# A change to a kernel

A Trainium2 kernel in raw Bass. Each change is traced through the code before it is run; then its result is given, and at the end why.

## The inputs

From the reference program:

~~~python
kernel_name = 'mk_conv_attn_hybrid_d4_conv_nchw512_r4_b388df'
~~~

The reference program's inputs, by name, type and shape:

~~~text
x: float32 [16, 128, 16, 16]
L0_conv_wq_r: float32 [128]
L0_conv_wv_r: float32 [64, 128]
L0_conv_w_up: float32 [128, 64]
L0_conv_wq_l: float32 [64, 128]
L0_conv_wv_l: float32 [64, 128]
L1_conv_W_fc: float32 [384, 128]
L1_conv_b_fc: float32 [384]
L1_conv_W_last: float32 [128, 128]
L1_conv_b_last: float32 [128]
L2_attn_Wq: float32 [128, 128]
L2_attn_Wk: float32 [128, 128]
L2_attn_Wv: float32 [128, 128]
L2_attn_Wo: float32 [128, 128]
L2_ffn_gate_weight: float32 [16, 128]
L2_ffn_w1: float32 [16, 512, 128]
L2_ffn_w2: float32 [16, 128, 512]
L3_attn_Wq: float32 [128, 128]
L3_attn_Wk: float32 [128, 128]
L3_attn_Wv: float32 [128, 128]
L3_attn_Wo: float32 [128, 128]
L3_attn_bo: float32 [128]
L3_ffn_Ws: float32 [128, 8]
L3_ffn_bs: float32 [8]
L3_ffn_W1: float32 [8, 128, 512]
L3_ffn_b1: float32 [8, 512]
L3_ffn_W2: float32 [8, 512, 128]
L3_ffn_b2: float32 [8, 128]
~~~

## The kernel

This version passes the check below. Parts that the changes do not touch are left out, as marked.

~~~python
import concourse.bass as bass
from concourse import mybir
from contextlib import ExitStack, contextmanager
FP32 = mybir.dt.float32
FP32R = mybir.dt.float32r
BF16 = mybir.dt.bfloat16
INT32 = mybir.dt.int32
UINT32 = mybir.dt.uint32
ALU = mybir.AluOpType
ACT = mybir.ActivationFunctionType
AX = mybir.AxisListType
C = 128
IMAGES, N = 16, 256
TOKENS = IMAGES * N
TILES = TOKENS // 128
H, D = 8, 16
# ... lines 17 to 19 left out
F = 512
# ... lines 21 to 24 left out
MASKED = -1e30
# ... lines 26 to 33 left out
        def sb(n, shape, dt=FP32):
            return ctx.enter_context(nc.sbuf_tensor(f"{name}_{n}", shape, dt))
        def sem(n):
            taken.append(ctx.enter_context(nc.semaphore(f"{name}_{n}")))
            return taken[-1]
# ... lines 39 to 51 left out
def spatial_gate(nc, x, x_in, w, xf, tokens, consts, ps):
    with stage(nc, "gate") as (sb, sem):
# ... lines 54 to 59 left out
        prob = sb("prob", [128, 2, 2, N])
# ... lines 61 to 83 left out
        prob_ready = sem("prob_ready")
# ... lines 85 to 99 left out
        with nc.Block() as block:
            @block.tensor
            def _(pe):
# ... lines 103 to 114 left out
                for m in range(IMAGES // 2):
                    pe.wait_ge(xn_ready, 2 * m + 2)
                    if m >= 2:
                        pe.wait_ge(prob_ready, m - 1)
# ... lines 119 to 131 left out
                nc.tensor.transpose(ps[0:C2, 4, 0:IMAGES], q_small[:], consts["ident"][0:IMAGES, 0:IMAGES])\
# ... lines 133 to 158 left out
            def _(act):
                act.wait_ge(var_ready, 1)
                nc.scalar.activation(square, dev, ACT.Sqrt).then_inc(std_ready, 1)
                for m in range(IMAGES // 2):
# ... lines 163 to 165 left out
                    for a in range(2):
                        b = 2 * m + a
                        last = nc.scalar.activation(prob[:, m % 2, a, :], ps[:, 1 + m % 2, a * N:(a + 1) * N], ACT.Exp,
                                                    bias=peak[:, b:b + 1], accum_out=total[:, b:b + 1])
                    last.then_inc(prob_ready, 1)
# ... lines 171 to 173 left out
                nc.scalar.activation(q_exp[:], ps[0:IMAGES, 3, 0:C2], ACT.Exp, bias=q_one[:, 0:1],
                                     accum_out=q_one[:, 1:2]).then_inc(small_on_act, 1)
# ... lines 176 to 194 left out
            def _(pool):
                for m in range(IMAGES // 2):
                    pool.wait_ge(prob_ready, m + 1)
                    if m >= 2:
                        pool.wait_ge(pooled_part, m - 1)
                    nc.gpsimd.tensor_tensor(weighted[:, m % 2], prob[:, m % 2], xn[:, 2 * m:2 * m + 2, :],
                                            ALU.mult).then_inc(weighted_ready, 1)
                for m in range(IMAGES // 2):
# ... lines 203 to 206 left out
                    nc.gpsimd.tensor_tensor(out[:, m % 2, :], gated[:, m % 2].rearrange("p a n -> p (a n)"),
                                            x[:, 2 * m:2 * m + 2, :].rearrange("p b n -> p (b n)"),
                                            ALU.add).then_inc(out_ready, 1)
            @block.vector
            def _(dve):
# ... lines 212 to 217 left out
                for b in range(IMAGES):
                    if b % 4 == 0:
                        dve.wait_ge(x_in[b // 4], 16)
                    last = nc.vector.bn_stats(stats[:, b, :], x[:, b, :])
                last.then_inc(stats_ready, 1)
# ... lines 223 to 226 left out
                last = nc.vector.tensor_tensor(dev, even, odd, ALU.subtract)
                last.then_inc(mean_ready, 1)
# ... lines 229 to 238 left out
                nc.vector.tensor_tensor(spread, spread, square, ALU.add).then_inc(spread_ready, 1)
                dve.wait_ge(grouped, 2)
                nc.vector.tensor_scalar(dev, ps[:, 0, 0:IMAGES], 1.0 / N, GN_EPS, ALU.mult,
                                        ALU.add).then_inc(var_ready, 1)
                dve.wait_ge(std_ready, 1)
                link(nc.vector.reciprocal(rstd, square))
                for b in range(IMAGES):
                    nc.vector.tensor_scalar(xn[:, b, :], x[:, b, :], group_mean[:, b:b + 1], rstd[:, b:b + 1],
                                            ALU.subtract, ALU.mult).then_inc(xn_ready, 1)
                for m in range(IMAGES // 2 + 2):
                    if m < IMAGES // 2:
                        dve.wait_ge(logits_ready, m + 1)
                        nc.vector.tensor_reduce(out=peak[:, 2 * m:2 * m + 2],
                                                in_=ps[:, 1 + m % 2, :].rearrange("p (b n) -> p b n", b=2),
                                                axis=AX.X, op=ALU.max, negate=True).then_inc(peak_ready, 1)
                    if m >= 2:
                        dve.wait_ge(weighted_ready, m - 1)
                        nc.vector.tensor_reduce(out=pooled[:, 2 * m - 4:2 * m - 2], in_=weighted[:, (m - 2) % 2],
                                                axis=AX.X, op=ALU.add).then_inc(pooled_part, 1)
                dve.wait_ge(prob_ready, IMAGES // 2)
                dve.wait_ge(pooled_part, IMAGES // 2)
                link(nc.vector.reciprocal(peak, total))
                nc.vector.tensor_tensor(pooled, pooled, peak, ALU.mult).then_inc(pooled_ready, 1)
# ... lines 262 to 265 left out
                nc.vector.tensor_tensor(summed, summed, gate, ALU.mult).then_inc(small_on_dve, 1)
                dve.wait_ge(small_on_pe, 3)
                nc.vector.tensor_reduce(out=q_one[:, 0:1], in_=ps[0:IMAGES, 3, 0:C2], axis=AX.X, op=ALU.max,
                                        negate=True).then_inc(small_on_dve, 1)
                dve.wait_ge(small_on_act, 2)
                link(nc.vector.reciprocal(q_one[:, 2:3], q_one[:, 1:2]))
                nc.vector.tensor_scalar(q_small[:], q_exp[:], q_one[:, 2:3], None, ALU.mult).then_inc(small_on_dve, 1)
# ... lines 273 to 283 left out
                for m in range(IMAGES // 2):
# ... lines 285 to 287 left out
                    for a in range(2):
                        b = 2 * m + a
                        last = nc.vector.scalar_tensor_tensor(out=gated[:, m % 2, a, :], in0=xn[:, b, :],
                                                              scalar=gate[:, b:b + 1], in1=place[:, m % 2, a, :],
                                                              op0=ALU.mult, op1=ALU.mult)
                    last.then_inc(gated_ready, 1)
                    for b in (2 * m + 4, 2 * m + 5):
                        if b < IMAGES:
# ... lines 296 to 304 stand in the diff
        full = None if softmax else sb("full", [128, 2, N])
        high = sb("high", [128, 2, 2, N], FP32R)
# ... lines 307 to 313 stand in the diff
        normedT = sb("normedT", [128, 2, 128])
        if softmax:
            negmax = sb("negmax", [128, 2, 2, 4])
            parts = sb("parts", [128, 2, 2, 2, 64], FP32R)
            maxT = sb("maxT", [128, 2, N], FP32R)
# ... lines 319 to 328 left out
        zeros_set = sem("zeros_set")
# ... lines 330 to 332 left out
        high_max = sem("high_max")
        parts_ready = sem("parts_ready")
        max_turned = sem("max_turned")
# ... lines 336 to 341 stand in the diff
        recip_ready = sem("recip_ready")
        normed_ready = sem("normed_ready")
        normed_turned = sem("normed_turned")
        normedT_ready = sem("normedT_ready")
        out_projected = sem("out_projected")
        tokens_ready = sem("tokens_ready")
        SCORE, KEY_SCORE, HEADS, MISC = 2, 4, 6, 7
        VALUES, OUTPUT = (MISC, MISC) if softmax else (2, 3)
# ... lines 350 to 355 stand in the diff
                step(2 * i + 1, 1)
                step(2 * i + 2, 0)
            for n in range(IMAGES - 1, IMAGES + 2):
                step(n, n % 2)
        AT = {
            "softmax": {
                "project": 1, "high": 1, "low": 2, "spread": (4, 5, 5, 7), "queries": (4, 6), "keys": (5, 7),
# ... lines 363 to 376 left out
        def runs(n):
            return not isinstance(n, int) or 0 <= n < IMAGES
        def after(n, images):
            return not isinstance(n, int) or n >= images
        def lagging(n, u, k):
            return (n, u, k - LAG) if k >= LAG else (n - 1, 1 - u, k + H - LAG)
        with nc.Block() as block:
            @block.gpsimd
            def _(pool):
                if softmax:
                    nc.gpsimd.memset(parts[:].bitcast(FP32), 0.0).then_inc(zeros_set, 1)
                nc.gpsimd.memset(vaug[:], 0.0).then_inc(zeros_set, 1)
                pool.wait_ge(zeros_set, 2 if softmax else 1)
                nc.gpsimd.memset(vaug[:, :, :, :, 16:17], 1.0).then_inc(zeros_set, 1)
                if o_bias is not None:
                    for t in range(0, TILES, 8):
# ... lines 393 to 398 stand in the diff
                    at = n * N if isinstance(n, int) else sp.snap(n * N)
                    if after(n, 2):
                        sp.wait_ge(v_projected, n - 1)
                    sp.dma_start(xs[:, u, :], src[:, bass.ds(at, N)]).then_inc(xs_ready[u], 16)
# ... lines 403 to 408 left out
            def _(pe):
# ... lines 410 to 447 left out
                def score(n, u, k):
# ... lines 449 to 456 left out
                        pe.wait_ge(max_ready, 1)
                    if k in (2, 4, 5, 6):
                        pe.wait_ge(max_ready, 8 * n + {2: 2, 4: 3, 5: 4, 6: 6}[k])
# ... lines 460 to 470 stand in the diff
                    if g == 0:
                        pe.wait_ge(max_ready, 8 * n + 5)
                    elif not isinstance(n, int) or n < IMAGES - 1:
                        pe.wait_ge(max_ready, 8 * n + 9)
                    for a in range(2):
                        mm = nc.tensor.transpose(ps[:, SCORE + max_bank[g], a * 128:(a + 1) * 128],
                                                 parts[:, g, a].bitcast(FP32).rearrange("p r h -> p (r h)"), ident[:])
                    mm.then_inc(max_turned, 1)
                def key_score(n, u, k):
                    stacks(n, k)
                    if softmax and k % 4 == 0:
                        pe.wait_ge(maxT_ready, 2 * n + k // 4 + 1)
                    if after(n, 1) or k >= 2:
                        pe.wait_ge(prob_ready, 8 * n + k - 1)
# ... lines 485 to 516 stand in the diff
                    if softmax:
                        pe.wait_ge(vaug_ready, IMAGES if isinstance(n, int) and n == IMAGES - 1 else n + 2)
                        if after(n, 1):
# ... lines 520 to 544 left out
                def step(n, u):
                    for k in range(H):
                        if softmax and runs(n):
                            score(n, u, k)
                        if not softmax and runs(lagging(n, u, k)[0]):
                            key_score(*lagging(n, u, k))
                        if k == AT["project_v"] and runs(n - 1):
                            project_v(n - 1, 1 - u)
                        if k == 1 and softmax and runs(n - 1):
                            turn_max(n - 1, 1)
                        if k == AT["project"] and runs(n + 1):
                            project(n + 1, 1 - u)
                        if k == AT["turn_heads"] and runs(n - 2):
                            turn_heads(n - 2)
                        if k == AT["weigh"][0] and runs(n - 1):
                            weigh(n - 1, 1 - u, 0)
                        if k == AT["turn_normed"] and runs(n - 2):
                            turn_normed(n - 2)
                        if k == 5 and softmax and runs(n):
                            turn_max(n, 0)
                        if k == AT["project_out"] and runs(n - 2):
                            project_out(n - 2)
                        if k == AT["weigh"][1] and runs(n - 1):
                            weigh(n - 1, 1 - u, 1)
                        for i in range(4):
                            if k == AT["spread"][i] and runs(n + 1):
                                spread_out(n + 1, 1 - u, i)
                        if softmax and runs(lagging(n, u, k)[0]):
                            key_score(*lagging(n, u, k))
                steps(pe, step)
            @block.scalar
            def _(act):
                def round_high(n, u):
                    act.wait_ge(qk_projected if softmax else full_ready, n + 1)
                    if after(n, 2):
                        act.wait_ge(spread, 4 * n - 4)
                    if q_bias is not None:
                        for i in range(2):
                            last = nc.scalar.activation(high[:, u, i, :], ps[:, u, i * N:(i + 1) * N], ACT.Identity,
                                                        bias=q_bias[:, i:i + 1])
                    elif softmax:
                        last = nc.scalar.activation(high[:, u].rearrange("p i n -> p (i n)"), ps[:, u, :], ACT.Copy)
                    else:
                        last = nc.scalar.activation(high[:, u], full[:], ACT.Copy)
                    last.then_inc(high_ready, 1)
# ... lines 590 to 601 left out
                def take_max(n, g):
# ... lines 603 to 605 left out
                    nc.scalar.activation(maxT[:, g, :], ps[:, SCORE + max_bank[g], 0:N],
                                         ACT.Copy).then_inc(maxT_ready, 1)
                def exponential(n, u, k):
# ... lines 609 to 615 stand in the diff
                    if after(n, 1):
                        act.wait_ge(heads_turned, n)
                    nc.scalar.activation(heads[:].rearrange("p g a n -> p (g a n)"), ps[:, HEADS, :],
# ... lines 619 to 630 left out
                def step(n, u):
                    for k in range(H):
                        if k == 1 and softmax and runs(n - 1):
                            take_max(n - 1, 1)
                        if k == AT["high"] and runs(n + 1):
                            round_high(n + 1, 1 - u)
                        if k == 5 and softmax and runs(n):
                            take_max(n, 0)
                        if k == AT["take_normed"] and runs(n - 2):
                            take_normed(n - 2)
                        if softmax and runs(lagging(n, u, k)[0]):
                            exponential(*lagging(n, u, k))
                        for g in range(2):
                            if k == AT["queries"][g] and not softmax and runs(n + 1):
                                take_queries(n + 1, 1 - u, g)
                            if k == AT["keys"][g] and runs(n + 1):
                                take_keys(n + 1, 1 - u, g)
                        if k == AT["take_heads"] and runs(n - 1):
                            take_heads(n - 1)
                steps(act, step)
            @block.vector
            def _(dve):
                def evacuate(n, u):
# ... lines 654 to 656 left out
                    nc.vector.tensor_scalar(full[:].rearrange("p g n -> p (g n)"), ps[:, u, :],
                                            0.0, LINEAR_EPS, ALU.max, ALU.add).then_inc(full_ready, 1)
                def find_low(n, u):
# ... lines 660 to 662 left out
                    if q_bias is not None:
                        for i in range(2):
                            last = nc.vector.scalar_tensor_tensor(
                                out=low[:, u, i, :], in0=ps[:, u, i * N:(i + 1) * N], scalar=q_bias[:, i:i + 1],
                                in1=high[:, u, i, :].bitcast(FP32), op0=ALU.add, op1=ALU.subtract)
                    else:
                        whole = ps[:, u, :] if softmax else full[:].rearrange("p g n -> p (g n)")
                        last = nc.vector.tensor_tensor(low[:, u].rearrange("p i n -> p (i n)"), whole,
                                                       high[:, u].bitcast(FP32).rearrange("p i n -> p (i n)"),
                                                       ALU.subtract)
                    last.then_inc(low_ready, 1)
# ... lines 674 to 679 left out
                def take_values(n, u):
                    dve.wait_ge(v_projected, n + 1)
                    if not after(n, 1):
                        dve.wait_ge(zeros_set, 3 if softmax else 2)
                    if after(n, 2):
                        dve.wait_ge(weighted, 2 * n - 2)
                    for a in range(2):
                        out = vaug[:, u, a, :, 0:16]
                        got = ps[:, VALUES, a * 128:(a + 1) * 128].rearrange("p (h d) -> p h d", d=D)
                        if v_bias is None:
                            last = nc.vector.tensor_copy(out, got)
                        else:
                            last = nc.vector.tensor_tensor(out, got, v_bias[:].rearrange("p (h d) -> p h d", d=D),
                                                           ALU.add)
                    last.then_inc(vaug_ready, 1)
                def maximum(n, k):
                    dve.wait_ge(scored, 8 * n + k + 1)
                    bank, g, h = ps[:, SCORE + score_bank[k], :], k // 4, k % 4
                    if mode == "softmax":
                        last = nc.vector.tensor_reduce(out=negmax[:, g, :, h],
# ... lines 700 to 708 stand in the diff
                    if not after(n, 1):
                        dve.wait_ge(zeros_set, 1)
# ... lines 711 to 720 stand in the diff
                        dve.wait_ge(weighted, 2 * n + k // 4 - 1)
                    nc.vector.tensor_tensor(prob[:, k, :], ps[:, KEY_SCORE + k % 2, 0:WIDE],
                                            mask["keep"][:], ALU.mult).then_inc(prob_ready, 1)
                def normalise(n):
# ... lines 725 to 731 left out
                    for a in range(2):
                        nc.vector.tensor_tensor(
                            normed[:, a], turned[:, :, a, :, 0:16],
                            recip[:, :, a, :, None].to_broadcast([128, 2, 4, 16]), ALU.mult).then_inc(normed_ready, 1)
                def add_out(n):
# ... lines 737 to 739 left out
                    at = tokens[:, bass.ds(2 * n, 2), :]
                    nc.vector.tensor_tensor(at, at, ps[:, OUTPUT, 0:N].rearrange("p (a c) -> p a c", a=2),
                                            ALU.add).then_inc(tokens_ready, 1)
# ... lines 743 to 748 left out
                def step(n, u):
                    for k in range(H):
                        if softmax and runs(n):
                            maximum(n, k)
                            if k % 4 == 3:
                                split_max(n, k // 4)
                        if not softmax and runs(lagging(n, u, k)[0]):
                            causal(*lagging(n, u, k))
                        if k == AT["project"] and not softmax and runs(n + 1):
                            evacuate(n + 1, 1 - u)
                        if k == AT["values"] and runs(n - 1):
                            take_values(n - 1, 1 - u)
                        if k == AT["low"] and runs(n + 1):
                            find_low(n + 1, 1 - u)
                        if k == AT["normalise"] and runs(n - 2):
                            normalise(n - 2)
                        for g in range(2):
                            if k == AT["queries"][g] and softmax and runs(n + 1):
                                take_queries(n + 1, 1 - u, g)
                        if k == AT["add_out"] and runs(n - 2):
                            add_out(n - 2)
                steps(dve, step)
def layer_norm(nc, name, tokens, normed, xf, ident, ps, gate=None):
    CHUNK = 8 if gate is None else 4
    CHUNKS = TILES // CHUNK
    with stage(nc, name) as (sb, sem):
# ... lines 775 to 785 left out
        with nc.Block() as block:
            @block.vector
            def _(dve):
                link = link_on(dve, chained)
                def measure(c):
                    for t in range(c * CHUNK, (c + 1) * CHUNK):
                        last = nc.vector.bn_stats(stats[:, t, :], tokens[:, t, :])
                    last.then_inc(stats_ready, 1)
                def variance(c):
                    dve.wait_ge(stats_ready, c + 1)
                    at = part(c)
# ... lines 797 to 801 left out
                    nc.vector.tensor_scalar(mean[:, at], mean[:, at], 0.5, None, ALU.mult).then_inc(mean_ready, 1)
# ... lines 803 to 806 left out
                def scale(c):
                    dve.wait_ge(std_ready, c + 1)
                    at = part(c)
                    link(nc.vector.reciprocal(rstd[:, at], std[:, at]))
                    dve.wait_ge(mean_ready, c + 1)
                    nc.vector.scalar_tensor_tensor(out=shift[:, at], in0=mean[:, at], scalar=-1.0, in1=rstd[:, at],
                                                   op0=ALU.mult, op1=ALU.mult).then_inc(scale_ready, 1)
                def normalise(c):
                    dve.wait_ge(scale_ready, c + 1)
                    for t in range(c * CHUNK, (c + 1) * CHUNK, 2):
                        last = nc.vector.tensor_scalar(normed[:, t, :], tokens[:, t, :], mean[:, t:t + 1],
                                                       rstd[:, t:t + 1], ALU.subtract, ALU.mult)
                    last.then_inc(dve_normed, 1)
# ... lines 820 to 827 left out
            def _(act):
# ... lines 829 to 838 left out
                for c in range(CHUNKS + 1):
                    if c < CHUNKS:
# ... lines 841 to 843 left out
                        for t in range(c * CHUNK + 1, (c + 1) * CHUNK, 2):
                            last = nc.scalar.activation(normed[:, t, :], tokens[:, t, :], ACT.Identity,
                                                        bias=shift[:, t:t + 1], scale=rstd[:, t:t + 1])
                        last.then_inc(act_normed, 1)
# ... lines 848 to 850 left out
            def _(pe):
                def logits(c):
                    pe.wait_ge(taken, c + 1)
                    experts = gate.shape[1]
                    for a in range(CHUNK):
                        at = (c * CHUNK + a) * experts
# ... lines 857 to 872 left out
def turn_experts(nc, raw, turned, arrived, ident, ps):
    def parts(stage_sem):
# ... lines 875 to 899 left out
        first = sb("first", [128, TILES])
# ... lines 901 to 925 left out
                nc.tensor.matmul(ps[:, 0, 0:TILES * experts], consts["before"][:], flat, start=True,
                                 stop=True).then_inc(counted, 1)
# ... lines 928 to 1060 left out
    def step(s, r):
        if r % GROUPED:
            return
        u = r // GROUPED
        at = s * 128 if isinstance(s, int) else sp.snap(s * 128)
        if past(s, BODY):
            sp.wait_ge(used, s - GROUPED)
        sp.dma_start(xs[:, u], slots[bass.ds(at, GROUPED * 128), :].rearrange("(a p) c -> p a c", p=128))\
            .then_inc(loaded[u], 16)
# ... lines 1070 to 1095 left out
        mm = nc.tensor.matmul(ps[:, bank + r % 2, c * 128:(c + 1) * 128], own[:, r % ring, c * 128:(c + 1) * 128],
                              xT[:, r % 4, :], start=True, stop=True)
# ... lines 1098 to 1120 left out
                def step(s, r):
                    if inside(s + 2):
                        turn(s + 2, (r + 2) % BODY)
                    multiply_up(nc, pe, own, 4, xT, own_ready, xT_ready, hidden_ready, up_done, ps, UP, s, r)
# ... lines 1125 to 1131 left out
                def step(s, r):
                    if inside(s + 2):
                        take(s + 2, (r + 2) % BODY)
                    act.wait_ge(up_done, s + 1)
                    if past(s, 2):
                        act.wait_ge(summed, s - 1)
                    nc.scalar.activation(hidden[:, r % 2, :], ps[:, UP + r % 2, :], ACT.Silu).then_inc(hidden_ready, 1)
# ... lines 1139 to 1150 left out
                def step(s, r):
                    if inside(s + 3):
                        fetch(s + 3, (r + 3) % BODY)
                    if past(s, 1):
                        total(s - 1, (r - 1) % BODY)
                slot_loop(dve, S2, step)
                total(S2 - 1, BODY - 1)
def mix_means(nc, partial, tile_choice, w2, inverse, weight, tokens, consts, ps):
    PARTS = TILES * E2 // 128
    PER = 128 // E2
    with stage(nc, "mix") as (sb, sem):
# ... lines 1162 to 1173 left out
        with nc.Block() as block:
# ... lines 1175 to 1182 left out
                    mm = nc.tensor.transpose(ps[0:S2, 1, c * 128:(c + 1) * 128], partial[:, :, c], consts["ident"][:])
# ... lines 1184 to 1214 left out
            def _(dve):
# ... lines 1216 to 1221 left out
                for e in range(E2):
# ... lines 1223 to 1225 left out
                    nc.vector.scalar_tensor_tensor(out=product[:], in0=ps[:, 2 + e % 6, :], scalar=inverse[:, e:e + 1],
                                                   in1=w2[:, e, :], op0=ALU.mult, op1=ALU.mult,
                                                   accum_out=means[:, 0, e:e + 1]).then_inc(product_done, 1)
# ... lines 1229 to 1236 left out
                last.then_inc(spread_ready, 1)
                for i in range(2 * PARTS):
                    dve.wait_ge(mixed, i + 1)
                    at = tokens[:, 4 * i:4 * i + 4, :]
                    nc.vector.tensor_tensor(at, at, ps[:, 2 + i % 4, :].rearrange("p (t c) -> p t c", c=C),
                                            ALU.add).then_inc(added, 1)
def expert_outputs(nc, slots, outputs, tile_expert, experts, b1_rows, consts, ps):
    with stage(nc, "expert") as (sb, sem):
# ... lines 1245 to 1249 left out
        before = sb("before", [128, 2, F])
# ... lines 1251 to 1262 left out
        with nc.Block() as block:
# ... lines 1264 to 1268 left out
                def step(s, r):
                    pool.wait_ge(y_ready, s + 1)
                    bound = s + TOKENS if isinstance(s, int) else pool.snap(s + TOKENS)
                    nc.gpsimd.indirect_dma_start(
                        out=outputs[:, :], out_offset=bass.IndirectOffsetOnAxis(ap=token[:, r:r + 1], axis=0),
                        in_=y[:, r, :], in_offset=None, bounds_check=bound, oob_is_err=False).then_inc(stored[r], 16)
# ... lines 1275 to 1290 left out
                nc.tensor.transpose(ps[:, BIAS, 0:E3 * FC], b1_rows[:], consts["ident"][0:E3 * FC, 0:E3 * FC])\
# ... lines 1292 to 1294 left out
                def step(s, r):
                    if inside(s + 2):
                        turn(s + 2, (r + 2) % BODY)
                    multiply_up(nc, pe, own, BODY, xT, own_ready, xT_ready, before_ready, up_done, ps, UP, s, r)
                    if past(s, 2):
                        down(s - 2, (r - 2) % BODY)
# ... lines 1301 to 1309 left out
                def step(s, r):
                    if inside(s + 2):
                        take(s + 2, (r + 2) % BODY)
                    act.wait_ge(before_ready, s + 1)
                    if past(s, 4):
                        act.wait_ge(down_done, s - 3)
                    nc.scalar.activation(hidden[:, r % 4, :], before[:, r % 2, :], ACT.Gelu).then_inc(hidden_ready, 1)
                slot_loop(act, S3, step)
            @block.vector
            def _(dve):
                def fetch(s, r):
                    fetch_weights(nc, dve, experts, own, BODY, tile_expert, y_ready, own_ready, s, r)
                def finish(s, r):
                    dve.wait_ge(down_done, s + 1)
                    nc.vector.tensor_tensor(y[:, r, :], ps[:, DOWN + r % 2, 0:C],
                                            own[:, r, at_b2:at_b2 + C], ALU.add).then_inc(y_ready, 1)
# ... lines 1326 to 1332 left out
                def step(s, r):
                    if inside(s + 3):
                        fetch(s + 3, (r + 3) % BODY)
                    dve.wait_ge(up_done, s + 1)
                    if past(s, BODY):
                        dve.wait_ge(stored[r], 2 * s - 2 * r)
                    nc.vector.tensor_copy(token[:, r:r + 1], xs[:, r // GROUPED, r % GROUPED, C:].bitcast(UINT32))\
                        .then_inc(token_ready, 1)
                    dve.wait_ge(token_ready, s + 1)
                    if past(s, 2):
                        dve.wait_ge(hidden_ready, s - 1)
                    nc.vector.tensor_tensor(before[:, r % 2, :].rearrange("p (c n) -> p c n", c=FC),
                                            ps[:, UP + r % 2, :].rearrange("p (c n) -> p c n", c=FC),
                                            own[:, r, at_b1:at_b2, None]
                                            .to_broadcast([128, FC, 128]), ALU.add).then_inc(before_ready, 1)
                    if past(s, 2):
                        finish(s - 2, (r - 2) % BODY)
# ... lines 1350 to 1352 left out
def add_outputs(nc, outputs, weight, tokens, gathered, out_dram, consts, ps):
    with stage(nc, "last") as (sb, sem):
# ... lines 1355 to 1357 left out
        with nc.Block() as block:
            @block.vector
            def _(dve):
                for g in range(8):
                    at = slice(4 * g, 4 * g + 4)
                    dve.wait_ge(arrived[g], 16)
                    nc.vector.tensor_tensor(gathered[:, at, :], gathered[:, at, :],
                                            weight[:, at, None].to_broadcast([128, 4, C]), ALU.mult).then_inc(scaled, 1)
                    dve.wait_ge(scaled, g + 1)
                    nc.vector.tensor_tensor(tokens[:, at, :], tokens[:, at, :], gathered[:, at, :],
                                            ALU.add).then_inc(added, 1)
# ... lines 1369 to 1396 left out
def build(nc, a, out):
    with ExitStack() as ctx:
        def sb(name, shape, dt=FP32, into=ctx):
            return into.enter_context(nc.sbuf_tensor(name, shape, dt))
        def sem(name):
            return ctx.enter_context(nc.semaphore(name))
        ps = ctx.enter_context(nc.psum_tensor("ps", [128, 8, 512], FP32))
        tokens = sb("tokens", [128, TILES, C])
        xf = sb("xf", [128, TOKENS])
        rows = sb("rows", [128, TILES, C + 1])
        normed = rows[:, :, 0:C]
        const_all = sb("const_all", [128, sum(width for width in CONSTS.values())])
        consts, at = {}, 0
# ... lines 1410 to 1417 stand in the diff
                 "wv_r": (a["L0_conv_wv_r"], [C2, C]), "w_up": (a["L0_conv_w_up"], [C, C2]),
                 "wq_l": (a["L0_conv_wq_l"], [C2, C]), "wv_l": (a["L0_conv_wv_l"], [C2, C])}
        w = {k: sb(f"w_{k}", shape) for k, (_, shape) in first.items()}
# ... lines 1421 to 1444 left out
        w1_raw = sb("w1_raw", [128, E2 * FC, C], into=experts2)
        w2 = sb("w2", [128, E2, F], into=experts2)
        first_input = ctx.enter_context(ExitStack())
# ... lines 1448 to 1454 stand in the diff
            pick32 = const_prep[:, sum(prep_widths[0:2]):]
            raw_fc = sb("raw_fc", [128, 3, C], into=prep)
            raw = sb("raw", [128, 5, C], into=prep)
# ... lines 1458 to 1462 left out
            with nc.Block() as block:
                @block.sync
                def _(sp):
# ... lines 1466 to 1491 left out
                    sp.wait_ge(consts_in, 16 * (1 + len(first)))
                    sp.wait_ge(raw_in, 16 * 17)
                @block.tensor
                def _(pe):
                    pe.wait_ge(consts_in, 16 * (1 + len(first)))
                    pe.wait_ge(raw_in, 16 * 17)
                    for t in range(3):
                        nc.tensor.transpose(ps[:, 0, t * 128:(t + 1) * 128], raw_fc[:, t, :], consts["ident"][:])
                    for i in range(4):
                        nc.tensor.transpose(ps[:, 1, i * 128:(i + 1) * 128], raw[:, i, :], consts["ident"][:])
                    nc.tensor.transpose(ps[:, 2, 0:128], raw[:, 4, :], consts["ident"][:])
                    nc.tensor.transpose(ps[:, 3, 0:E2], raw_gate[:], consts["ident"][0:E2, 0:E2]).then_inc(turned, 1)
# ... lines 1504 to 1507 left out
                    mm = nc.tensor.matmul(ps[:, 5, 0:128], consts["ones"][0:1, 0:128],
                                          fc_bias[:].rearrange("o (h t d) -> o t h d", h=H, t=3)[:, 2],
                                          start=True, stop=True)
                    mm.then_inc(turned, 1)
# ... lines 1512 to 1519 stand in the diff
                    nc.vector.tensor_copy(fcT[:], ps[:, 0, 0:384]).then_inc(copied, 1)
                    nc.vector.tensor_copy(wo[0][:], ps[:, 1, 0:128])
# ... lines 1522 to 1525 left out
                    fc = fcT[:].rearrange("p (h t d) -> p t h d", h=H, t=3)
                    bias = fc_bias[:].rearrange("p (h t d) -> p t h d", h=H, t=3)
                    scale = float(D) ** -0.5
# ... lines 1529 to 1531 left out
                    nc.vector.tensor_copy(wv[0][:].rearrange("p (h d) -> p h d", h=H), fc[:, 2])
                    nc.vector.tensor_scalar(wqk[1][:, 0, :], ps[:, 1, 128:256], scale, None, ALU.mult)
                    nc.vector.tensor_copy(wqk[1][:, 1, :], ps[:, 1, 256:384])
                    nc.vector.tensor_scalar(wide_bias[:, 0:128].rearrange("p (h d) -> p h d", h=H), bias[:, 0], scale,
                                            None, ALU.mult)
                    nc.vector.tensor_copy(wide_bias[:, 128:256].rearrange("p (h d) -> p h d", h=H), bias[:, 1])\
                        .then_inc(biased, 1)
                    dve.wait_ge(turned, 2)
# ... lines 1540 to 1546 stand in the diff
        attention(nc, "softmax", xf, tokens, weights[0], ident, q_bias, v_bias, o_bias[:, 0, :], spread_rows, pick,
                  masks, ps)
        layer_norm(nc, "norm0", tokens, normed, xf, ident, ps)
        attention(nc, "window", xf, tokens, weights[1], ident, None, None, None, spread_rows, pick, masks, ps)
        layer_norm(nc, "norm1", tokens, normed, None, ident, ps, gate2)
# ... lines 1552 to 1560 left out
        with nc.Block() as block:
            @block.sync
            def _(sp):
                sp.dma_start(experts3[:, :, 0:F], a["L3_ffn_W1"].rearrange("e d f -> d e f")).then_inc(last_in, 16)
                for k in range(FC):
                    at = F + k * C
# ... lines 1567 to 1585 left out
def constants():
# ... lines 1587 to 1589 left out
    by_query = [row + 128 * i - column for i in range(2)]
    by_key = [column - (row + 128 * i) for i in range(2)]
    def blocks(first, second):
        return np.concatenate([first, second], 1)
    def seen(d):
        return np.where((d >= 0) & (d < WINDOW), 0, MASKED)
    p3, column3 = np.arange(128)[:, None, None], np.arange(128)[None, None]
    pair = np.arange(4)[None, :, None]
    same = (p3 // 16 == 2 * pair + column3 // 64) & (p3 % 16 == column3 % 16)
    time = column3 % 64 // 16
    spread = np.stack([same & (time % 2 == 0), same & (time % 2 == 1),
                       same & (time // 2 == 0), same & (time // 2 == 1)], 1)
    arrays = {
        "ident": np.eye(128, dtype=np.float32),
# ... lines 1604 to 1611 stand in the diff
        "index": np.tile(np.arange(E2, dtype=np.float32) - E2, (128, 1)),
        "row": p.astype(np.float32),
        "token": (p + 128 * np.arange(TILES)[None]).astype(np.float32),
        "tile": np.tile(np.arange(S2, dtype=np.float32), (128, 1)),
        "part": (p // E2 == np.arange(128 // E2)[None]).astype(np.float32),
    }
    prep = [arrays.pop(k) for k in ("window", "spread", "pick")]
# ... lines 1619 to 1635 left out
~~~

## The check

Each version is built for the chip and then run in the instruction-level simulator with its race detector on. The run must end, and the outputs must be finite and agree with the reference within bounds. A version can fail by a data race, a semaphore race, a deadlock, NaN or inf, wrong values, a read of memory that it has not written, or a refusal by the build. The simulator fills memory that was never written with NaN and refuses most reads of bytes that still belong to an earlier tile.

## Change 1, to the kernel above

~~~diff
--- before.py
+++ after.py
@@ -296,9 +296,12 @@
                             widen(b)
 def attention(nc, mode, src, tokens, w, ident, q_bias, v_bias, o_bias, spread_rows, pick, mask, ps):
     softmax = mode != "linear"
-    pieces = [(0, 2, 0), (1, 2, 256)] if mode == "softmax" else [(0, 1, 0), (1, 2, 128)]
-    blocks = [(0, 0, 2, 0), (1, 0, 2, 256)] if mode == "softmax" else [(0, 0, 2, 0), (1, 1, 1, 256)]
-    WIDE = 128 * sum(m for _, _, m, _ in blocks)
+    pieces = {"softmax": [(0, 0, 256, 0), (1, 0, 256, 256)], "window": [(0, 0, 128, 0), (1, 64, 192, 128)],
+              "linear": None}[mode]
+    blocks = {"softmax": [(0, 0, 256, 0), (1, 0, 256, 256)], "window": [(0, 0, 192, 0), (1, 128, 128, 192)],
+              "linear": [(0, 0, 256, 0), (1, 128, 128, 256)]}[mode]
+    WIDE = sum(m for _, _, m, _ in blocks)
+    ROOM = 384 if mode == "window" else WIDE
     LAG = 6
     with stage(nc, mode) as (sb, sem):
         xs = sb("xs", [128, 2, N])
@@ -307,7 +310,7 @@
         low = sb("low", [128, 2, 2, N], FP32R)
         stack = sb("stack", [128, 2, 8, N], FP32R)
         vaug = sb("vaug", [128, 2, 2, H, 32])
-        prob = sb("prob", [128, H, WIDE])
+        prob = sb("prob", [128, H, ROOM])
         heads = sb("heads", [128, 2, 2, 128])
         recip = sb("recip", [128, 2, 2, 4])
         normed = sb("normed", [128, 2, 2, 4, 16])
@@ -336,6 +339,8 @@
         maxT_ready = sem("maxT_ready")
         key_scored = sem("key_scored")
         prob_ready = sem("prob_ready")
+        causal_kept = sem("causal_kept")
+        masked = sem("masked")
         weighted = sem("weighted")
         heads_ready = sem("heads_ready")
         heads_turned = sem("heads_turned")
@@ -350,6 +355,10 @@
         score_bank = [0, 1, 1, 0, 1, 0, 0, 1]
         max_bank = [1, 0]
         def steps(engine, step):
+            if mode == "window":
+                for n in range(IMAGES + 2):
+                    step(n, n % 2)
+                return
             for n in range(3):
                 step(n, n % 2)
             with engine.Fori(1, IMAGES // 2 - 1) as i:
@@ -393,6 +402,25 @@
                         nc.gpsimd.tensor_tensor(tokens[:, t:t + 8, :], tokens[:, t:t + 8, :],
                                                 o_bias[:, None, :].to_broadcast([128, 8, C]), ALU.add)\
                             .then_inc(bias_added, 1)
+                def keep_window(n, u, k):
+                    pool.wait_ge(prob_ready, 8 * n + k + 1)
+                    both = prob[:, k - 1:k + 1, :].rearrange("p h (b n) -> p h b n", b=2)
+                    causal, window = both[:, :, :, 0:128], both[:, :, :, 64:192]
+                    nc.gpsimd.affine_select(out=causal, in_=causal, pattern=[[0, 2], [0, 2], [1, 128]], base=0,
+                                            channel_multiplier=-1, compare_op=ALU.is_ge, fill=0.0)\
+                        .then_inc(causal_kept, 1)
+                    pool.wait_ge(causal_kept, 4 * n + k // 2 + 1)
+                    nc.gpsimd.affine_select(out=window, in_=window, pattern=[[0, 2], [0, 2], [-1, 128]], base=-1,
+                                            channel_multiplier=1, compare_op=ALU.is_ge, fill=0.0)\
+                        .then_inc(masked, 1)
+                def step(n, u):
+                    for k in range(1, H, 2):
+                        if runs(lagging(n, u, k)[0]):
+                            keep_window(*lagging(n, u, k))
+                if mode == "window":
+                    nc.gpsimd.memset(prob[:, :, WIDE:], 0.0).then_inc(zeros_set, 1)
+                    pool.wait_ge(zeros_set, 4)
+                    steps(pool, step)
             @block.sync
             def _(sp):
                 def load(n, u):
@@ -460,11 +488,9 @@
                     rows = slice(64 * (k % 2), 64 * (k % 2) + 64)
                     q, key = stack[rows, u, k // 2, :], stack[rows, u, 4 + k // 2, :]
                     bank = ps[:, SCORE + score_bank[k], :]
-                    if mode == "window":
-                        nc.tensor.matmul(bank[:, 0:WIDE], mask["ident"][:], mask["rows"][:], start=True, stop=False)
-                    for a, m, at in pieces:
-                        mm = nc.tensor.matmul(bank[:, at:at + 128 * m], q[:, a * 128:(a + 1) * 128], key[:, 0:128 * m],
-                                              start=mode != "window", stop=mode != "window" or a == 1)
+                    for a, first, m, at in pieces:
+                        mm = nc.tensor.matmul(bank[:, at:at + m], q[:, a * 128:(a + 1) * 128], key[:, first:first + m],
+                                              start=True, stop=True)
                     mm.then_inc(scored, 1)
                 def turn_max(n, g):
                     pe.wait_ge(parts_ready, 2 * n + g + 1)
@@ -485,32 +511,35 @@
                     rows = slice(64 * (k % 2), 64 * (k % 2) + 64)
                     q, key = stack[rows, u, k // 2, :], stack[rows, u, 4 + k // 2, :]
                     bank = ps[:, KEY_SCORE + k % 2, :]
-                    if mode == "window":
-                        nc.tensor.matmul(bank[:, 0:WIDE], mask["ident"][:], mask["columns"][:], start=True, stop=False)
-                    for b, a, m, at in blocks:
-                        out, queries = bank[:, at:at + 128 * m], slice(a * 128, (a + m) * 128)
+                    for b, first, m, at in blocks:
+                        out, queries = bank[:, at:at + m], slice(first, first + m)
                         if softmax:
                             nc.tensor.matmul(out, pick[rows, k % 4, :], maxT[rows, k // 4, queries],
-                                             start=mode == "softmax", stop=False)
+                                             start=True, stop=False)
                         mm = nc.tensor.matmul(out, key[:, b * 128:(b + 1) * 128], q[:, queries],
-                                              start=not softmax, stop=mode != "window" or b == 1)
+                                              start=not softmax, stop=True)
                     mm.then_inc(key_scored, 1)
                 def weigh(n, u, g):
                     if g == 0:
                         pe.wait_ge(vaug_ready, n + 1)
                         if after(n, 1):
                             pe.wait_ge(heads_ready, n)
-                    pe.wait_ge(prob_ready, 8 * n + 4 * g + 4)
-                    if mode == "softmax":
-                        products = [(0, 0, 2, 0, True, False), (1, 0, 2, 256, False, True)]
+                    if mode == "window":
+                        pe.wait_ge(masked, 4 * n + 2 * g + 2)
                     else:
-                        products = [(0, 0, 1, 0, True, True), (0, 1, 1, 128, True, False), (1, 1, 1, 256, False, True)]
-                    for b, a, m, at, start, stop in products:
+                        pe.wait_ge(prob_ready, 8 * n + 4 * g + 4)
+                    products = {"softmax": [(0, 0, 256, 0, True, False), (1, 0, 256, 256, False, True)],
+                                "window": [(0, 0, 128, 0, True, True), (0, 128, 64, 128, True, False),
+                                           (1, 128, 128, 192, False, True)],
+                                "linear": [(0, 0, 128, 0, True, True), (0, 128, 128, 128, True, False),
+                                           (1, 128, 128, 256, False, True)]}[mode]
+                    for b, first, m, at, start, stop in products:
                         for h in range(4):
-                            c = g * N + a * 128
-                            mm = nc.tensor.matmul(ps[32 * h:32 * h + 32, HEADS, c:c + m * 128],
+                            c = g * N + first
+                            mm = nc.tensor.matmul(ps[32 * h:32 * h + 32, HEADS, c:c + m],
                                                   vaug[:, u, b, 4 * g + h, :],
-                                                  prob[:, 4 * g + h, at:at + m * 128], start=start, stop=stop)
+                                                  prob[:, 4 * g + h, at:at + m], start=start, stop=stop,
+                                                  skip_group_check=mode == "window")
                     mm.then_inc(weighted, 1)
                 def turn_heads(n):
                     pe.wait_ge(heads_ready, n + 1)
@@ -609,7 +638,7 @@
                     act.wait_ge(key_scored, 8 * n + k + 1)
                     if after(n, 1):
                         act.wait_ge(weighted, 2 * n + k // 4 - 1)
-                    nc.scalar.activation(prob[:, k, :], ps[:, KEY_SCORE + k % 2, 0:WIDE],
+                    nc.scalar.activation(prob[:, k, 0:WIDE], ps[:, KEY_SCORE + k % 2, 0:WIDE],
                                          ACT.Exp).then_inc(prob_ready, 1)
                 def take_heads(n):
                     act.wait_ge(weighted, 2 * n + 2)
@@ -700,9 +729,10 @@
                                                        in_=bank.rearrange("p (a n) -> p a n", a=2),
                                                        axis=AX.X, op=ALU.max, negate=True)
                     else:
-                        for a, m, at in pieces:
-                            last = nc.vector.tensor_reduce(out=negmax[:, g, a, h:h + 1], in_=bank[:, at:at + 128 * m],
-                                                           axis=AX.X, op=ALU.max, negate=True)
+                        for a, first, m, at in pieces:
+                            last = nc.vector.tensor_tensor_reduce(
+                                out=bank[:, at:at + m], in0=bank[:, at:at + m], in1=mask["rows"][:, at:at + m], scale=1.0,
+                                scalar=MASKED, op0=ALU.add, op1=ALU.max, accum_out=negmax[:, g, a, h:h + 1])
                     last.then_inc(max_ready, 1)
                 def split_max(n, g):
                     dve.wait_ge(max_ready, 8 * n + 4 * g + 4)
@@ -711,10 +741,20 @@
                     else:
                         dve.wait_ge(max_turned, 2 * n + g - 1)
                     both = negmax[:, g, :, None, :].to_broadcast([128, 2, 2, 4])
-                    nc.vector.tensor_copy(parts[:, g, :, :, 0:4], both).then_inc(high_max, 1)
-                    dve.wait_ge(high_max, 2 * n + g + 1)
-                    nc.vector.tensor_tensor(parts[:, g, :, :, 4:8], both, parts[:, g, :, :, 0:4].bitcast(FP32),
-                                            ALU.subtract).then_inc(parts_ready, 1)
+                    high_part, low_part = parts[:, g, :, :, 0:4], parts[:, g, :, :, 4:8]
+                    if mode == "softmax":
+                        nc.vector.tensor_copy(high_part, both).then_inc(high_max, 1)
+                        dve.wait_ge(high_max, 2 * n + g + 1)
+                        nc.vector.tensor_tensor(low_part, both, high_part.bitcast(FP32),
+                                                ALU.subtract).then_inc(parts_ready, 1)
+                    else:
+                        nc.vector.tensor_scalar(high_part, both, -1.0, None, ALU.mult).then_inc(high_max, 1)
+                        dve.wait_ge(high_max, 2 * n + g + 1)
+                        for a in range(2):
+                            last = nc.vector.scalar_tensor_tensor(
+                                out=low_part[:, a], in0=both[:, a], scalar=-1.0, in1=high_part[:, a].bitcast(FP32),
+                                op0=ALU.mult, op1=ALU.subtract)
+                        last.then_inc(parts_ready, 1)
                 def causal(n, u, k):
                     dve.wait_ge(key_scored, 8 * n + k + 1)
                     if after(n, 1):
@@ -1410,8 +1450,7 @@
         for k, width in CONSTS.items():
             consts[k] = const_all[:, at:at + width]
             at += width
-        ident16 = sb("ident16", [128, 128], BF16)
-        window = sb("window", [128, 2, 3 * 128], BF16)
+        window = sb("window", [128, 320], BF16)
         spread_rows = sb("spread_rows", [128, 4, 4, 128], FP32R)
         pick = sb("pick", [128, 4, 128], FP32R)
         first = {"wq_r": (a["L0_conv_wq_r"].rearrange("(c o) -> c o", o=1), [C, 1]),
@@ -1448,7 +1487,7 @@
         x = sb("x", [128, IMAGES, N], into=first_input)
         x_in = [sem(f"x_in{i}") for i in range(4)]
         with ExitStack() as prep:
-            prep_widths = (2 * 3 * 128, 4 * 4 * 128, 4)
+            prep_widths = (320, 4 * 4 * 128, 4)
             const_prep = sb("const_prep", [128, sum(prep_widths)], into=prep)
             window32 = const_prep[:, 0:prep_widths[0]]
             spread32 = const_prep[:, prep_widths[0]:sum(prep_widths[0:2])]
@@ -1512,8 +1551,7 @@
                 @block.vector
                 def _(dve):
                     dve.wait_ge(turned, 1)
-                    nc.vector.tensor_copy(ident16[:], consts["ident"][:])
-                    nc.vector.tensor_copy(window[:].rearrange("p i n -> p (i n)"), window32)
+                    nc.vector.tensor_copy(window[:], window32)
                     nc.vector.tensor_copy(spread_rows[:].rearrange("p i g n -> p (i g n)"), spread32)
                     nc.vector.tensor_copy(rows[:, :, C:C + 1].bitcast(UINT32), consts["token"][:, :, None])
                     nc.vector.tensor_copy(pick[:], pick32[:, :, None].to_broadcast([128, 4, 128]))
@@ -1540,7 +1578,7 @@
                     nc.vector.tensor_copy(q_bias[:], ps[:, 4, 0:2])
                     nc.vector.tensor_copy(v_bias[:], ps[:, 5, 0:128])
         ident = consts["ident"]
-        masks = {"ident": ident16, "rows": window[:, 0], "columns": window[:, 1], "keep": consts["causal"]}
+        masks = {"rows": window, "keep": consts["causal"]}
         weights = [{"qk": wqk[i], "v": wv[i], "o": wo[i]} for i in range(3)]
         spatial_gate(nc, x, x_in, w, xf, tokens, consts, ps)
         first_input.close()
@@ -1604,8 +1642,7 @@
         "group": (p // GROUP == p.T // GROUP).astype(np.float32) / GROUP,
         "before": (p < p.T).astype(np.float32),
         "ones": np.ones((128, 128), np.float32),
-        "window": blocks(blocks(seen(by_query[0])[:, 0:128], seen(by_query[1])),
-                         blocks(seen(by_key[0]), seen(by_key[1])[:, 128:])).astype(np.float32),
+        "window": blocks(seen(by_query[0])[:, 0:128], seen(by_query[1])[:, 64:]).astype(np.float32),
         "causal": blocks(by_key[0] >= 0, by_key[1][:, 128:] >= 0).astype(np.float32),
         "spread": spread.reshape(128, 16 * 128).astype(np.float32),
         "pick": ((p % 64 < 8) & (p % 4 == np.arange(4)[None])).astype(np.float32),
~~~

### Trace

1. Hunks in order.
- `pieces`, `blocks`: now (index, first, width, at). `WIDE` is 512, 320, 384 for softmax, window, linear. `ROOM` is 384 for window.
- `prob` gets `ROOM` columns. Semaphores `causal_kept` and `masked` are added.
- `steps` unrolls fully for window, n = 0..17.
- Pool gains the pad memset and `keep_window`.
- `score`, `key_score`: the mask matmuls go, and starts and stops change.
- `weigh`: waits on `masked`, has new products and `skip_group_check`.
- `exponential` writes `0:WIDE`.
- `maximum` uses `tensor_tensor_reduce` in place in the score bank. `split_max` negates.
- `ident16` goes, `window` shrinks to [128, 320] bf16, and constants and widths follow.

2. Widths. Window blocks are 192 + 128 = 320. Piece 0 takes keys 0..127 at column 0; piece 1 takes keys 64..255 at columns 128..319. The constant is `seen(by_query[0])[:, 0:128]` (128 wide) beside `[:, 64:]` of the second (192 if by_query is 256 wide), total 320, matching `prep_widths` and the tile. Softmax keeps 512 and its old slices; linear gives slices identical to the old ones, and `pieces` being None is only read under `score` and `maximum`, which do not run for linear. How the prep arrays are packed is in left-out lines.

3. Are the dropped keys really invisible? Query 128 + r with key below 64 has distance of at least 65. The selects on Pool fix the window at 64: window column j of block 0 is query 64 + j, kept when p - 1 - j >= 0, that is distance 64 + j - p < 64. WINDOW itself is unseen; 64 agrees with the cuts. Block 0 stops at query 191, the last that key 127 can reach (distance 64 is out, key 127 reaches 190). Block 1 holds queries 128..255, and local query j >= key p is the causal test `-p + j >= 0`. Both selects are right.

4. Does the second select touch unwritten bytes? With b=2 and n=192, block 1's `64:192` is columns 256..383, of which 320..383 are padding. `memset(prob[:, :, WIDE:], 0.0)` writes them and `pool.wait_ge(zeros_set, 4)` waits. Window increments are parts, vaug, ones, pad: exactly 4. The exponential writes only 0:320, so the padding stays zero.

5. Can the fourth increment spoil `take_values`' wait of 3? The ones and pad memsets are both on Pool, with no wait between them. The Trainium skill's page on PSUM says the GpSimdE queue is strict FIFO, while its GPSIMD page warns that consecutive instructions are no barrier between cores. That warning concerns reading partitions another core wrote; an instruction completes when all eight cores have finished, and every core runs in order, so the ones memset completes before the pad one. The third count is therefore the ones memset.

6. Pool counts. Step n=0: k=1,3,5 map to image -1 and are skipped; k=7 gives (0,1), which waits `prob_ready` 2 and then `causal_kept` 1. Step 1: (0,3) waits 4 and `causal_kept` 2; (0,5) waits 6 and 3; (0,7) waits 8 and 4; then (1,1) waits 10 and 5. Step 16 finishes image 15 with `prob_ready` 128 and `causal_kept` 64. `masked` reaches 64. The select between overlapping columns 64..127 is ordered by the `causal_kept` wait.

7. `weigh(n, u, g)` waits `masked` 4n+2g+2: image 0 needs 2 for heads 0..3 (pairs k=1,3) and 4 for heads 4..7; image 15 needs 62 and 64. Those follow from the same exponentials the old `prob_ready` wait needed, and Pool waits for nothing from weigh, so no new cycle arises. Overwrite by the next image: `exponential` waits `weighted` 2n + k//4 - 1, which is weigh(n-1, g), itself after `masked`. Pool's in-place writes to those heads are therefore ordered too.

8. PSUM flags in `weigh`. Per quadrant h: columns c..c+127 start True; 128..191 start True; then 128..255 start False. Could columns 192..255 add onto the previous image? A start clears the bits of the whole 2 KiB bank for the quadrant (the Trainium skill, PSUM page), and the second product's start is the last one before the third. So 128..191 add and 192..255 overwrite. With g=1 the clear leaves g=0's data alone, and nothing accumulates there any more. Loops over h touch other quadrants only.

9. `key_score`: block 0 is pick with start True then key with start False; block 1's start clears block 0's bits only after it is complete. Columns are 0..191 and 192..319. `score` has two independent starts on disjoint columns. All fit a bank.

10. `maximum`: in0 and out are PSUM fp32, in1 is SBUF bf16, so there is one PSUM input and a four-byte PSUM write, both legal. The accumulator result goes to `negmax` as the positive masked maximum, starting from -1e30. Is the new DVE write ordered against PE? It occupies the span the old read did; `max_ready` is on the second instruction, and `score` waits such as `8 * n + {2: 2, 4: 3, 5: 4, 6: 6}[k]` cover reuse: k=2 (bank 1) waits for k=1; k=4 (bank 1) waits for k=2; k=5 (bank 0) for k=3; k=6 for k=5. `turn_max` g=0 waits 8n+5 for bank 1. The waits for k=0 are partly left out.

11. `split_max` sign: high = -max rounded, low = (both * -1) - high, the remainder of -max. `high_max` orders them. The scalar form per a has shapes [128,2,4] each. The transposes thus still get minus the maximum.

12. Unmasked scores now pass through exp before selection: a masked key may exceed the row's maximum. The result is finite unless the gap passes about 88, which is unlikely for layer-normed inputs with scaled queries; the select then discards it.

13. Unrolling: n=0..17 with u = n % 2 is the same sequence as 0..2, the loop's 3..14, then 15..17. `after` and `runs` handle integers. For turn_max(15,1) the branch is skipped but `parts_ready` 32 follows every maximum. Image 0's prologue is in left-out lines and does not depend on `steps`.

14. Memory: window `prob` stays at 384 columns, and the `window` and `ident16` tiles shrink or go. No printed line still reads `mask["ident"]` or `mask["columns"]`.

15. Weighing. No fault was found. The riskiest new access is the third weigh product over columns 192..255, closed by the whole-bank clear of `(0, 128, 64, 128, True, False)`; next is the select reading the padding, closed by `pool.wait_ge(zeros_set, 4)`. The remaining doubt is builder acceptance of `tensor_tensor_reduce` and `affine_select` forms, and exp range. The forecast is a pass.

Verdict before the run: it passes the check (chance of passing: 77 in 100).

### Result

The version passed the check. It also gave the right result on a Trainium2 chip.

## Why change 1 passed

A near version failed with a data race:

~~~text
RaceCondition: Single-core race (core 0)
READ(window_prob) without proper synchronization with prior op WRITE(window_prob) which is Pool instruction #34, but this READ is only synchronized with Pool instructions through #32.
Prior Instruction I-2739 :  PL TensorScalarAffineSelect wait:S[window_prob_ready]>=2 out=[dt.float32@window_prob_set:[[3072, 128], [192, 4], [1, 128]]] in=[R[Pool_zero], dt.float32@window_prob_set:[[3072, 128], [192, 4], [1, 128]]] base=0 pattern=[[0, 2], [0, 2], [1, 128]] channel_multiplier=-1 compare_op=AluOpType.is_ge fill_value=nan 
[cut]
~~~

From that version to this one:

~~~diff
--- before.py
+++ after.py
@@ -340,4 +340,5 @@
         key_scored = sem("key_scored")
         prob_ready = sem("prob_ready")
+        causal_kept = sem("causal_kept")
         masked = sem("masked")
         weighted = sem("weighted")
@@ -407,5 +408,7 @@
                     causal, window = both[:, :, :, 0:128], both[:, :, :, 64:192]
                     nc.gpsimd.affine_select(out=causal, in_=causal, pattern=[[0, 2], [0, 2], [1, 128]], base=0,
-                                            channel_multiplier=-1, compare_op=ALU.is_ge, fill=0.0)
+                                            channel_multiplier=-1, compare_op=ALU.is_ge, fill=0.0)\
+                        .then_inc(causal_kept, 1)
+                    pool.wait_ge(causal_kept, 4 * n + k // 2 + 1)
                     nc.gpsimd.affine_select(out=window, in_=window, pattern=[[0, 2], [0, 2], [-1, 128]], base=-1,
                                             channel_multiplier=1, compare_op=ALU.is_ge, fill=0.0)\
~~~

The easiest place to break is `keep_window`, which runs two `affine_select` instructions in place on Pool. The first rewrites `both[:, :, :, 0:128]`. The second reads and rewrites `both[:, :, :, 64:192]`. In each 192-column block they share columns 64..127, so the second must see the finished writes of the first. `pool.wait_ge(causal_kept, 4 * n + k // 2 + 1)` holds it until the first has incremented `causal_kept`. The counts fit: image 0 asks for 1, 2, 3, 4, and image 1 starts at 5.

The near version has neither that increment nor that wait. Its message names I-2739, a select with `base=0`, `channel_multiplier=-1`, `pattern=[[0, 2], [0, 2], [1, 128]]` and a wait of 2 on `window_prob_ready`: the causal select of the first pair. The write is Pool #34, and the reader is synchronized only through #32. The reader's own line is cut; it is likely the window select that follows.

The deciding rule comes from the message: issue order on Pool does not order a read after a write. The Trainium skill's GPSIMD page states the hazard for partitions that a different core wrote. Both selects cover the same 128 partitions, so each core rereads its own writes, a case that page leaves open. The near version on a chip: not run.

The trace in hindsight. The forecast was right. Step 6 decided it: "The select between overlapping columns 64..127 is ordered by the `causal_kept` wait", with thresholds that recount correctly. It got one line, and step 15 ranked the third weigh product and the padding as the riskiest accesses instead, though the near run shows this wait is needed. One clause is false: step 3 calls query 191 the last that key 127 can reach, while its own parenthesis rightly gives 190; the extra column is zeroed by the window select, so the verdict does not change. Step 5's order of the two memsets rests on inference from queue order. Steps 2, 10 and 13 lean in part on left-out lines, and step 12 on a guess about score ranges. The pass settles the builder's acceptance of `tensor_tensor_reduce` and `affine_select`, and the exp range for these inputs.

To carry over. When two in-place Pool instructions on overlapping slices replace a mask, intersect their column ranges and look for a semaphore wait between them; the checker does not accept Pool queue order for a read after a write.
